# A change to a kernel

A Trainium2 kernel in raw Bass. Each change is traced through the code before it is run; then its result is given, and at the end why.

## The inputs

From the reference program:

~~~python
kernel_name = 'mk_adaln_attn_ffn_d1_seqx_r8_7fe160'
~~~

The reference program's inputs, by name, type and shape:

~~~text
x: float32 [128, 32, 512]
itok_B_0_15: int32 [128]
itok_B_8_3872: int32 [128]
L0_cond_weights: float32 [16, 32, 32]
L0_attn_Wq_c: float32 [192, 512]
L0_attn_bq_c: float32 [192]
L0_attn_Wq_up: float32 [6144, 192]
L0_attn_bq_up: float32 [6144]
L0_attn_Wkv_c: float32 [128, 512]
L0_attn_bkv_c: float32 [128]
L0_attn_Wkv_up: float32 [8192, 64]
L0_attn_bkv_up: float32 [8192]
L0_attn_Wo: float32 [512, 128]
L0_attn_bo: float32 [512]
L0_cond2_log_dt: float32 [32]
L0_cond2_C: float32 [32, 64, 2]
L0_cond2_log_A_real: float32 [32, 64]
L0_cond2_A_imag: float32 [32, 64]
L0_cond2_D: float32 [32]
L0_ffn_qweight: int32 [512, 384]
L0_ffn_weight_scale: float32 [512, 1]
L0_ffn_weight_zero_point: float32 [512, 1]
L0_ffn_bias: float32 [512]
~~~

## The kernel

This version passes the check below. Parts that the changes do not touch are left out, as marked.

~~~python
from contextlib import ExitStack
import math
import concourse.bass as bass
from concourse import mybir
F32 = mybir.dt.float32
F32R = mybir.dt.float32r
I32 = mybir.dt.int32
ALU = mybir.AluOpType
ACT = mybir.ActivationFunctionType
AX = mybir.AxisListType
P = 128
B, C, T = 128, 32, 512
NH = 32
QL, KVL, NOPE, ROPE, VH = 192, 64, 128, 64, 128
QH = NOPE + ROPE
NCOND = 16
NMODE = 64
TT = T // P
QUADS = NH // 4
NPAIR = NH // 2
SCALE = 1.0 / math.sqrt(QH)
HALF = T // 2
SB = 16
ST = SB * C
HT = ST // 2
NS = B // SB
GH = NH // 2
GP = GH // 2
NU = 2 * NS
MAGIC = 1.5 * 2.0 ** 23
# ... lines 31 to 34 left out
PI_HI = 6.28125
PI_MID = math.floor((2 * math.pi - PI_HI) * 2.0 ** 20) / 2.0 ** 20
PI_LO = 2 * math.pi - PI_HI - PI_MID
PI_IN = 3.1415925
LA, LC = 16, 32
KPAD = 127
KROW = KPAD + T + 1
class Memory:
    def __init__(self, nc):
        self.nc, self.ctx = nc, ExitStack()
    def sb(self, name, shape, dt=F32):
        return self.ctx.enter_context(self.nc.sbuf_tensor(name, shape, dt))
    def sem(self, name):
        return self.ctx.enter_context(self.nc.semaphore(name))
    def free(self):
        self.ctx.close()
def f(ap):
    return ap.bitcast(F32)
def exp_begun(dve, chain, x, k, poly):
    chain(dve.tensor_scalar(x, x, -87.0, 88.3, ALU.max, ALU.min))
    chain(dve.tensor_scalar(k, x, LOG2E, MAGIC, ALU.mult, ALU.add))
    chain(dve.tensor_scalar(k, k, MAGIC, None, ALU.subtract))
    chain(dve.scalar_tensor_tensor(out=x, in0=k, scalar=-LN2_HI, in1=x, op0=ALU.mult, op1=ALU.add))
    chain(dve.scalar_tensor_tensor(out=x, in0=k, scalar=-LN2_LO, in1=x, op0=ALU.mult, op1=ALU.add))
    chain(dve.tensor_scalar(poly, x, 1.0 / math.factorial(8), None, ALU.mult))
    for c in range(7, 3, -1):
        chain(dve.scalar_tensor_tensor(out=poly, in0=poly, scalar=1.0 / math.factorial(c), in1=x,
                                       op0=ALU.add, op1=ALU.mult))
def exp_ended(dve, chain, x, k, e2, poly):
    for c in range(3, 0, -1):
        chain(dve.scalar_tensor_tensor(out=poly, in0=poly, scalar=1.0 / math.factorial(c), in1=x,
                                       op0=ALU.add, op1=ALU.mult))
    chain(dve.tensor_scalar(e2, k, 127.0, None, ALU.add))
    chain(dve.tensor_scalar(e2, e2, 23, None, ALU.logical_shift_left))
    two_k = e2.bitcast(F32)
    chain(dve.scalar_tensor_tensor(out=k, in0=poly, scalar=1.0, in1=two_k, op0=ALU.add, op1=ALU.mult))
    chain(dve.tensor_tensor(poly, poly, two_k, ALU.mult))
    chain(dve.scalar_tensor_tensor(out=poly, in0=two_k, scalar=-1.0, in1=poly, op0=ALU.add, op1=ALU.add))
def reduce_angle(dve, chain, theta, k):
    chain(dve.tensor_scalar(k, theta, INV_2PI, MAGIC, ALU.mult, ALU.add))
    chain(dve.tensor_scalar(k, k, MAGIC, None, ALU.subtract))
    for part in (PI_HI, PI_MID, PI_LO):
        chain(dve.scalar_tensor_tensor(out=theta, in0=k, scalar=-part, in1=theta, op0=ALU.mult, op1=ALU.add))
    chain(dve.tensor_scalar(k, theta, INV_2PI, MAGIC, ALU.mult, ALU.add))
    chain(dve.tensor_scalar(k, k, MAGIC, -2 * math.pi, ALU.subtract, ALU.mult))
    chain(dve.tensor_tensor(theta, theta, k, ALU.add))
    chain(dve.tensor_scalar(theta, theta, -PI_IN, PI_IN, ALU.max, ALU.min))
class Map:
    def __init__(self, nc):
        self.nc, self.at = nc, -(-nc.sbuf_base // 32) * 32
    def room(self, nbytes):
        at, self.at = self.at, self.at + nbytes
        return at
    def tile(self, name, shape, dt=F32, at=None):
        n = 4 * math.prod(shape[1:])
        if at is None:
            at = self.room(-(-n // 32) * 32)
        return self.nc.alloc_sbuf_tensor_at(name, shape, dt, offset=at)
def build(nc, d, out):
    mem = Memory(nc)
    scratch_taps = nc.dram_tensor("taps_scratch", (C, KROW), F32, kind="Internal").ap()
    ps = mem.ctx.enter_context(nc.psum_tensor("ps", [P, 8, 512], F32))
    m = Map(nc)
    t = m.tile
    NL = 2 * LA + LC
    HC = 8
    ident = t("ident", [P, P])
    columns = t("columns", [P, 8])
    bq_c, bkv_c, bv_sum, l_pos = columns[:, 0:2], columns[:, 2:3], columns[:, 3:4], columns[:, 4:5]
# ... lines 104 to 112 left out
    kv = t("kv", [P, ST])
# ... lines 114 to 118 left out
    KB = 1024
# ... lines 120 to 146 left out
    o_sum = t("o_sum", [VH, C, B], at=o_at)
# ... lines 148 to 175 left out
    def small(name, shape, dt=F32):
        at = small_at[0]
        small_at[0] += -(-4 * math.prod(shape[1:]) // 32) * 32
        assert small_at[0] <= zl_at - 128
        return t(name, shape, dt, at=at)
# ... lines 181 to 193 left out
    R, RX = 6, 10
# ... lines 195 to 247 left out
    BT, BS, BZ, BO, BX = 0, 2, 4, 6, 7
    ZBANK = ((BZ, BZ + 1), (BS, BS + 1), (BT, BT + 1), (BX, BZ))
    SBANK = (BS, BS + 1, BT, BT + 1)
    LAT_BANK = (BO, BX) + (BO,) * (QUADS - 2)
    TURN_BANK = (BS, BZ)
    FFN_BANK = (BX, BS, BS + 1, BZ)
    LAST = NU - 1
    LAG = 3
# ... lines 256 to 262 left out
    def x_arrived(i):
        return (s["x1_loaded"], 16) if i == 1 else (s["x_loaded"], 16 * max(1, i))
    x_v = d["x"].rearrange("(g b) c t -> (b c) g t", b=4)
    def tiles(tile):
        return tile[:].rearrange("b (t j) -> b t j", t=TT)
    def backwards(tile):
        return tiles(tile)[:, :, ::-1]
    with nc.Block() as block:
        @block.sync
        def _(sp):
# ... lines 273 to 293 left out
            def load_x(i):
                sp.wait_ge(s["h_ready"], 2 * i)
                sp.dma_start(x_in[:], x_v[:, 2 * i:2 * i + 2, :]).then_inc(s["x_loaded"], 16)
            def load_latent(k):
                sp.wait_ge(s["ct_done"], 2 * k + 2)
                if k >= 1:
                    sp.wait_ge(s["z_ready"], 8 * k)
                else:
                    sp.wait_ge(s["c_zero"], 1)
                for b in range(4):
                    for half in range(2):
                        row = 64 * (b % 2) + 32 * half
                        sp.dma_start(f(c_tok[row:row + 32, :, b // 2:8:2, 64 * half:64 * half + 64]),
                                     f(ctok[32 * b:32 * b + 32, :, :, :])).then_inc(s["c_loaded"], 16)
            load_x(2)
            load_latent(0)
            load_x(3)
            for k in range(2, NS):
                load_x(2 * k)
                load_latent(k - 1)
                if k == 5:
                    sp.wait_ge(s["taps_done"], 3)
                    sp.dma_start(scratch_taps[:, KPAD:KPAD + T].rearrange("h (a c) -> a h c", a=LA),
                                 taps).then_inc(s["taps_stored"], 16)
                load_x(2 * k + 1)
            sp.wait_ge(s["q_ready"], 2 * NS)
            sp.dma_start(qw[:], d["L0_ffn_qweight"].rearrange("(t n) k -> n t k", n=P)).then_inc(s["ffn_in"], 16)
            sp.dma_start(zp[:], d["L0_ffn_weight_zero_point"].rearrange("(t n) a -> n (t a)", n=P),
                         allow_slow_non_contiguous=True).then_inc(s["ffn_in"], 16)
            sp.dma_start(len_i[:], d["itok_B_8_3872"].partition_broadcast(P)).then_inc(s["len_in"], 16)
            sp.wait_ge(s["h_ready"], 4 * NS)
            sp.dma_start(wo_raw[:], d["L0_attn_Wo"].rearrange("(t n) k -> n t k", n=P)).then_inc(s["wo_in"], 16)
            load_latent(NS - 1)
            sp.wait_ge(s["t_ready"], GH * LAST)
            row = lambda name: d[name].rearrange("n a -> (n a)").partition_broadcast(P)
# ... lines 329 to 336 left out
            def load_toep(c):
                src = bass.AP(scratch_taps.tensor, c * KROW, [[1, P], [1, T]])
                sp.dma_start(toep[c % R][:], src).then_inc(ring_toep[c % R], 16)
            def load(c):
                sp.wait_ge(s["conv_ready"], c - R + 1)
                load_toep(c)
                if c + RX - R < C:
                    load_x1(c + RX - R)
            def store(c):
                sp.wait_ge(s["res_done"], c + 1)
                sp.dma_start(out[:, c, :], res[c % 3][:]).then_inc(stored[c % 3], 16)
            def load_x1(c):
                sp.dma_start(x_s[c % RX][:], d["x"][:, c, :]).then_inc(ring_x[c % RX], 16)
# ... lines 350 to 363 left out
        def _(pool):
# ... lines 365 to 382 left out
            def gather(i):
                if i >= 4:
                    pool.wait_ge(s["mix_ready"], i - 1)
                for g in range(2):
                    pool.indirect_dma_start(gathered[i % 2][:, g, :], None,
                                            d["L0_cond_weights"].rearrange("s c e -> (s c) e"),
                                            bass.IndirectOffsetOnAxis(ap=row_of[:, 2 * i + g:2 * i + g + 1], axis=0)
                                            ).then_inc(gather_in[i % 2], 16)
            def mixing(i):
                pool.wait_ge(gather_in[i % 2], 32 * (i // 2))
                pool.wait_ge(s["h_ready"], 2 * i if i > 2 else 2)
                if i == 2:
                    pool.wait_ge(s["mix_ready"], 2)
                pool.tensor_tensor(mix[:].rearrange("p g (b e) -> p g b e", b=4),
                                   gathered[i % 2][:].unsqueeze(2).broadcast_to([P, 2, 4, C]),
                                   block_of[:].unsqueeze(1).unsqueeze(3).broadcast_to([P, 2, 4, C]),
                                   ALU.mult).then_inc(s["mix_ready"], 1)
# ... lines 400 to 419 left out
            def front_begun(u):
                if u % 2 == 0 and u + 2 < 2 * NS:
                    mixing(u + 2)
            def front_ended(u):
                if u % 2 == 0 and u + 2 < 2 * NS:
                    mixing(u + 3)
                    if u + 4 < 2 * NS:
                        gather(u + 4)
                        gather(u + 5)
            steps = [0]
            def chain(ins):
                steps[0] += 1
                ins.then_inc(s["pool_step"], 1)
                pool.wait_ge(s["pool_step"], steps[0])
            def prob_low(u, n):
                pool.wait_ge(s["ph_done"], 4 * u + n + 1)
                pool.tensor_tensor(flat(pT_low_of(u)[:, n]), flat(pT_of(u)[:, n]), f(flat(pT_high[:, n])),
                                   ALU.subtract).then_inc(s["pl_done"], 1)
            def decay(c):
                hs = slice(HC * c, HC * c + HC)
                pool.tensor_tensor(turns, by_h(0, hs), by_l(pos), ALU.mult).then_inc(s["decay_go"], 1)
            def decayed(c):
                hs = slice(HC * c, HC * c + HC)
                th, tu = th_of(hs), turns
                wide = lambda n: parT[:, n, hs].unsqueeze(2).broadcast_to([P, HC, LA])
                pool.wait_ge(s["decay_done"], c + 1)
                chain(pool.tensor_tensor(th, th, tu, ALU.mult))
                chain(pool.tensor_tensor(g_t[:, hs, :], g_t[:, hs, :], wide(2), ALU.mult))
                chain(pool.tensor_tensor(tu[:, :, 0, :], theta[:, hs, LA:2 * LA], wide(3), ALU.mult))
                chain(pool.tensor_tensor(g_t[:, hs, :], g_t[:, hs, :], tu[:, :, 0, :], ALU.add))
# ... lines 450 to 469 left out
            def with_bo(c):
                pool.wait_ge(ring_x[c % RX], 16 * (c // RX + 1))
                pool.tensor_tensor(x_s[c % RX][:], x_s[c % RX][:], bo[:], ALU.add).then_inc(s["xb_done"], 1)
# ... lines 473 to 489 left out
        def _(pe):
            def three(out, lh, ll, rh, rl, start=True, stop=True):
                pe.matmul(out, lh, rh, start=start, stop=False)
                pe.matmul(out, lh, rl, start=False, stop=False)
                return pe.matmul(out, ll, rh, start=False, stop=stop)
            def mixed_x(i):
                pe.wait_ge(*x_arrived(i))
                pe.wait_ge(s["mix_ready"], i + 1)
                if i >= 1:
                    pe.wait_ge(s["h_low_done"], 2 * i)
                else:
                    pe.wait_ge(s["wcT_done"], 3)
                if i >= 2:
                    pe.wait_ge(s["s_taken"], 4 * (2 * (i // 2)))
                x_t, mix_t = (x_in1, mix1) if i == 1 else (x_in, mix)
                for n in range(2):
                    for t_ in range(2):
                        for g in range(2):
                            tt = 2 * n + t_
                            o = t_ * HT + g * P
                            mm = pe.matmul(ps[:, BT + n, o:o + P], x_t[:, g, tt * P:(tt + 1) * P],
                                           mix_t[:, g, :], start=True, stop=True)
                    mm.then_inc(s["h_ready"], 1)
            def project(i):
                if i >= 1:
                    pe.wait_ge(s["kv_done"], i)
                    pe.wait_ge(s["q_done"], 2 * i)
                for k, out_ in ((2, ps[:, BZ, 0:HT]), (0, ps[:, BX, 0:HT]), (1, ps[:, BX, HT:2 * HT])):
                    for tt in range(TT):
                        if k == 2 and tt % 2 == 0:
                            pe.wait_ge(s["h_low_done"], 2 * i + tt // 2 + 1)
                        mm = three(out_, wcT_high[:, tt, k, :], wcT_low[:, tt, k, :],
                                   h_high[:, tt, :], h_low[:, tt, :], tt == 0, tt == TT - 1)
                    if k == 1:
                        mm.then_inc(s["q_ready"], 1)
                    if k == 2:
                        mm.then_inc(s["kv_ready"], 1)
            def turn_latent(i):
                pe.wait_ge(s["kv_done"], i + 1)
                if i >= 1:
                    pe.wait_ge(s["ct_done"], i)
                for g in range(2):
                    o = (i % 2) * HT + g * P
                    mm = pe.transpose(ps[:, BZ + 1, g * P:(g + 1) * P], kv[:, o:o + P], ident[:])
                mm.then_inc(s["ct_ready"], 1)
            def products(g):
# ... lines 536 to 543 left out
                if g >= 2:
                    taken = g - 1 if g == 2 else g
                    pe.wait_ge(s["lat_done"], taken)
                    pe.wait_ge(s["mb_done"], 2 * taken)
# ... lines 548 to 553 left out
            def turned_weights(g):
                pe.wait_ge(s["lat_done"], g + 1)
                if g >= 2:
                    pe.wait_ge(s["fold_done"], 2 * (g - 1))
                if g == 1:
                    pe.wait_ge(s["ct_done"], 2)
                if g == 6:
                    pe.wait_ge(s["s_taken"], 2)
                a, b = TURN_BANK[g % 2], TURN_BANK[g % 2] + 1
                for p in range(2):
                    for k, src in enumerate((lat[g % 2][:, p, :], wq_rope[:, 2 * g + p, :])):
                        for bank, cols, rows in ((a, src[:, 0:P], P), (b, src[:, P:QL], QL - P)):
                            heads = ps[0:rows, bank, p * 256:(p + 1) * 256].rearrange("q (e n) -> q e n", e=2)
                            mm = pe.transpose(heads[:, :, 64 * k:64 * k + 64], cols, ident[:])
                mm.then_inc(s["fold_ready"], 1)
            def values_weights(n):
                if n == 0:
                    pe.wait_ge(s["wv_in"], 16)
                    pe.wait_ge(s["lat_done"], 2)
                    pe.wait_ge(s["mb_done"], 4)
                else:
                    pe.wait_ge(s["wvT_done"], n)
                for p in range(4 * n, 4 * n + 4):
                    mm = pe.transpose(ps[:, BX, (p % 4) * P:(p % 4 + 1) * P],
                                      wv[:, 2 * p:2 * p + 2, :].rearrange("v h c -> v (h c)"), ident[:])
                mm.then_inc(s["wvT_ready"], 1)
            def turned_par():
                pe.wait_ge(s["par_ready"], 1)
                pe.wait_ge(s["lat_done"], QUADS)
                pe.wait_ge(s["mb_done"], 2 * QUADS)
                for n in range(4):
                    mm = pe.transpose(ps[:, BO, n * C:(n + 1) * C], par[:, n, :], ident[0:C, 0:C])
                mm.then_inc(s["par_turned"], 1)
            def fold(u, j0, j1):
                k, g = u // 2, u % 2
                if j0 == 0:
                    pe.wait_ge(s["q_high_done"], 4 * k + 4)
                    if u >= 2:
                        pe.wait_ge(s["zl_done"], 8 * (u - 1))
                    if u >= 1:
                        pe.wait_ge(s["s_taken"], 4 * u)
                def head(j):
                    return ps[:, BT + j % 2, :], (GH * g + j) // 4, slice((j % 4) * P, (j % 4 + 1) * P)
                def by_high(j):
                    if GH * u + j >= 2:
                        pe.wait_ge(s["qt_done"], GH * u + j - 1)
                    out_, q, cols = head(j)
                    if u < 2 and j % 4 == 0:
                        pe.wait_ge(s["fold_done"], 2 * q + 2)
                    pe.matmul(out_, m0_high[:, q, cols], q0_high[:], start=True, stop=False)
                    pe.matmul(out_, m0_low[:, q, cols], q0_high[:], start=False, stop=False)
                    pe.matmul(out_, m1[:, q, cols], q1_high[:], start=False, stop=False)
                def by_low(j):
                    out_, q, cols = head(j)
                    pe.matmul(out_, m0_high[:, q, cols], q0_low[:], start=False, stop=False)
                    pe.matmul(out_, m1[:, q, cols], q1_low[:], start=False, stop=True).then_inc(s["t_ready"], 1)
                for j in range(j0, j1, 2):
                    by_high(j)
                    if j == 0 and g == 0:
                        by_high(j + 1)
                        pe.wait_ge(s["q_done"], 4 * k + 4)
                        by_low(j)
                    else:
                        by_low(j)
                        by_high(j + 1)
                    by_low(j + 1)
            def scores(u, n):
                pe.wait_ge(s["qt_done"], GH * u + GH)
                if u == 0 and n == 0:
                    pe.wait_ge(s["fold_done"], 2 * QUADS - 4)
                if u == LAST:
                    pe.wait_ge(s["wfT_done"], 2 * TT)
                elif u >= 1:
                    pe.wait_ge(s["zl_done"], 8 * (u - 1) + 3 + n)
                for b in range(4):
                    tok = slice((4 * n + b) * C, (4 * n + b + 1) * C)
                    for half in range(2):
                        row = 64 * (b % 2) + 32 * half
                        mm = pe.matmul(ps[row:row + 32, SBANK[n], (b // 2) * 256:(b // 2 + 1) * 256],
                                       kv[:, tok], qt[:, half:GH:2, tok], start=True, stop=True)
                mm.then_inc(s["s_ready"], 1)
            def values(u, n):
                if n == 0:
                    pe.wait_ge(s["c_loaded"], 128 * (u // 2) + 128)
                    pe.wait_ge(s["ct_done"], min(2 * NS, 2 * ((u + 1) // 2) + 2))
                    if u == 0:
                        pe.wait_ge(s["wvT_done"], 4)
                        pe.wait_ge(s["fold_done"], 2 * QUADS)
                taken = 4 * (u + 2 if u == LAST - 1 else u + 1)
                if n == 1:
                    pe.wait_ge(s["s_taken"], taken)
                if n == 2:
                    pe.wait_ge(s["qt_done"], GH * min(u + 2, NU))
                    pe.wait_ge(s["s_taken"], taken)
                if n == 3:
                    pe.wait_ge(s["q_done"], min(4 * NS, 4 * ((u + 1) // 2) + 4))
                    pe.wait_ge(s["zl_done"], 8 * u + 1)
                    if u == 8:
                        pe.wait_ge(s["taps_done"], 2)
                pe.wait_ge(s["pl_done"], 4 * u + n + 1)
                for b in range(2):
                    cols = slice(b * 256, (b + 1) * 256)
                    for r, (x, p_) in enumerate(((0, pT_high), (1, pT_high), (0, pT_low_of(u)))):
                        for e in range(2):
                            rows = slice(64 * e, 64 * e + 64)
                            mm = pe.matmul(ps[:, ZBANK[n][e], cols], c_tok[rows, x, 2 * n + b, :],
                                           p_[rows, n, b, :, :].rearrange("p a n -> p (a n)"),
                                           start=(r == 0), stop=(r == 2))
                mm.then_inc(s["z_ready"], 1)
            def output(u, n):
                k, g = u // 2, u % 2
                if n == 0:
                    pe.wait_ge(s["zl_done"], 8 * u + 8)
                    if u == 0:
                        pe.wait_ge(s["parT_done"], 1)
                    if g == 0 and k >= 1:
                        pe.wait_ge(s["o_done"], k)
                for a in (2 * n, 2 * n + 1):
                    p = GP * g + a
                    mm = three(ps[:, BO, :], wvT_high[:, p, :], wvT_low[:, p, :],
                               z_high[:, :, a, :], z_low[:, :, a, :], p == 0, p == NPAIR - 1)
                if n == 3:
                    mm.then_inc(s["out_done"], 1)
            def tap_products(n):
                pe.wait_ge(s["gf_ready"], 1)
                if n == 0:
                    pe.wait_ge(s["q_done"], 20)
                else:
                    pe.wait_ge(s["taps_done"], 1)
                for h in range(16 * n, 16 * n + 16):
                    mm = pe.matmul(ps[0:LA, BX, (h % 16) * LC:(h % 16 + 1) * LC], g_t[:, h, :],
                                   theta[:, h, 2 * LA:NL], start=True, stop=True)
                mm.then_inc(s["taps_ready"], 1)
            def turned_ffn(k):
                pe.wait_ge(s["wf_ready"], TT)
                for n in range(TT):
                    mm = pe.transpose(ps[:, FFN_BANK[k], n * P:(n + 1) * P], wf[:, n, k * P:(k + 1) * P], ident[:])
                mm.then_inc(s["wfT_ready"], 1)
            def turned_wo():
                pe.wait_ge(s["wo_in"], 16)
                pe.wait_ge(s["wfT_done"], 2 * TT)
                for n in range(TT):
                    mm = pe.transpose(ps[:, BX, n * P:(n + 1) * P], wo_raw[:, n, :], ident[:])
                mm.then_inc(s["woT_ready"], 1)
            pe.wait_ge(s["cond_in"], 32)
            for g in range(4):
                pe.wait_ge(s["chooser_ready"], g + 1)
                for k in range(4):
                    mm = pe.matmul(ps[:, BZ + 1 + g // 2, C * g:C * g + C], chooser[g][:, k, :], cond_w[:, k, :],
                                   start=(k == 0), stop=(k == 3))
                mm.then_inc(s["first_mix"], 1)
# ... lines 705 to 718 left out
            mixed_x(1)
            turn_latent(0)
            project(1)
            turn_latent(1)
            pe.wait_ge(s["wk_in"], 16)
            products(0)
# ... lines 725 to 729 left out
            for g in range(4):
                fold(0, 4 * g, 4 * g + 4)
                products(g + 3)
                turned_weights(g + 2)
                values_weights(g)
            products(7)
            for n in range(4):
                scores(0, n)
            for u in range(1, NU):
                for j in range(4):
                    fold(u, 4 * j, 4 * j + 4)
                    if u == 1 and j < 2:
                        turned_weights(6 + j)
                    if u == LAST:
                        turned_ffn(j)
                if u == 1:
                    turned_par()
                if u == LAST:
                    for n in range(4):
                        scores(u, n)
                for n in range(4):
                    values(u - 1, n)
                if u < LAST:
                    for n in range(4):
                        scores(u, n)
                output(u - 1, 0)
                i = u + 1
                if u % 2 == 1 and i < 2 * NS:
                    mixed_x(i)
                    output(u - 1, 1)
                    project(i)
                    output(u - 1, 2)
                    mixed_x(i + 1)
                    turn_latent(i)
                    output(u - 1, 3)
                    project(i + 1)
                    turn_latent(i + 1)
                else:
                    output(u - 1, 1)
                    if u == 8:
                        tap_products(0)
                    if u == LAST:
                        turned_wo()
                    output(u - 1, 2)
                    output(u - 1, 3)
                    if u == 8:
                        tap_products(1)
            for n in range(4):
                values(LAST, n)
            for n in range(4):
                output(LAST, n)
            def attention_out(c):
                q, g, j = c % 2, (c // 4) % 2, c % 4
# ... lines 783 to 792 left out
            def turned(c):
                q = c % 2
                pe.wait_ge(s["x1_done"], c + 1)
                if c >= 2:
                    pe.wait_ge(s["x1T_done"], c - 1)
                else:
                    pe.wait_ge(s["s_taken"], 4 * NU)
                for t_ in range(TT):
                    mm = pe.transpose(ps[:, 2 + q, t_ * P:(t_ + 1) * P], x1[q][:, t_ * P:(t_ + 1) * P], ident[:])
                mm.then_inc(s["b_ready"], 1)
            def convolved(c):
                q = c % 2
                pe.wait_ge(s["x1T_done"], c + 1)
                pe.wait_ge(ring_toep[c % R], 16 * (c // R + 1))
                if c >= 2:
                    pe.wait_ge(s["y_done"], c - 1)
                for e in range(TT):
                    mm = pe.matmul(ps[:, 4 + q, e * P:T], toep[c % R][:, e * P:(e + 1) * P],
                                   x1T[q][:, 0:TT - e, :].rearrange("p t b -> p (t b)"), start=(e == 0),
                                   stop=(e == TT - 1))
                mm.then_inc(s["conv_ready"], 1)
            def projected(c):
                q = c % 2
                pe.wait_ge(s["yl_done"], c + 1)
                if c >= 1:
                    pe.wait_ge(s["f_taken"], c)
                    pe.wait_ge(s["sum_taken"], c)
                else:
                    pe.wait_ge(s["o_done"], NS)
                    pe.wait_ge(s["woT_done"], 1)
                    pe.wait_ge(s["one_ready"], 2)
                for k in range(TT):
                    for part in (y_high[q], y_low[q]):
                        first, last = k == 0 and part is y_high[q], k == TT - 1 and part is y_low[q]
                        pe.matmul(ps[:, 6, 0:HALF], part[:, k, :], wfT_a[:, k, :], start=first, stop=last)
                        mm = pe.matmul(ps[:, 7, 0:HALF + 2], part[:, k, :], wfT_b[:, k, :], start=first, stop=last)
                mm.then_inc(s["f_ready"], 1)
            for c in range(C + LAG):
# ... lines 831 to 839 left out
        def _(act):
# ... lines 841 to 847 left out
            act.dma_start(bq_c[64:P, 1:2], col(d["L0_attn_bq_c"][P:QL])).then_inc(s["bias_in"], 16)
            act.dma_start(bkv_c[:], col(d["L0_attn_bkv_c"])).then_inc(s["bias_in"], 16)
            def mixed_high(i):
                for n in range(2):
                    act.wait_ge(s["h_ready"], 2 * i + n + 1)
                    act.copy(h_high[:, 2 * n:2 * n + 2, :].rearrange("p a n -> p (a n)"),
                             ps[:, BT + n, :]).then_inc(s["h_high_done"], 1)
            def projected(i):
                cols = slice((i % 2) * HT, (i % 2 + 1) * HT)
                if i == 0:
                    act.wait_ge(s["bias_in"], 16 * 6)
                act.wait_ge(s["kv_ready"], i + 1)
                act.activation(kv[:, cols], ps[:, BZ, 0:HT], ACT.Identity, bias=bkv_c[:, 0:1]).then_inc(s["kv_done"], 1)
                act.wait_ge(s["q_ready"], i + 1)
                act.activation(q0_high[:, cols], ps[:, BX, 0:HT], ACT.Identity,
                               bias=bq_c[:, 0:1]).then_inc(s["q_high_done"], 1)
                act.activation(q1_high[:, cols], ps[:, BX, HT:2 * HT], ACT.Identity,
                               bias=bq_c[:, 1:2]).then_inc(s["q_high_done"], 1)
            def latent(i):
                act.wait_ge(s["ct_ready"], i + 1)
                if i >= 2:
                    act.wait_ge(s["c_loaded"], 128 * (i // 2))
                act.copy(ctok[:, 0, 2 * (i % 2):2 * (i % 2) + 2, :],
                         ps[:, BZ + 1, 0:2 * P].rearrange("p (g c) -> p g c", g=2)[:, :, 0:64]).then_inc(s["ct_high_done"], 1)
            def lat_taken(g):
                act.wait_ge(s["lat_ready"], g + 1)
                if g >= 2:
                    act.wait_ge(s["fold_ready"], g - 1)
                act.copy(lat[g % 2][:], ps[:, LAT_BANK[g], 0:2 * QL + 2].rearrange("p (a c) -> p a c", a=2)[:, :, 0:QL]
                         ).then_inc(s["lat_done"], 1)
            def weights_high(g):
                a, b = TURN_BANK[g % 2], TURN_BANK[g % 2] + 1
                act.wait_ge(s["fold_ready"], g + 1)
                act.copy(m0_high[:, g, :], ps[:, a, :]).then_inc(s["fold_high"], 1)
                act.copy(m1[0:64, g, :], ps[0:64, b, :]).then_inc(s["fold_high"], 1)
            def angle_sin(c):
                act.wait_ge(s["turn_go"], c + 1)
                act.activation(theta[:, HC * c:HC * c + HC, :], theta[:, HC * c:HC * c + HC, :],
                               ACT.Sin).then_inc(s["turn_sin"], 1)
            def decay_exp(c):
                act.wait_ge(s["decay_go"], c + 1)
                act.activation(turns, turns, ACT.Exp).then_inc(s["decay_done"], 1)
            def fold(u, j0, j1):
                if u == 0 and j0 == 0:
                    act.wait_ge(s["wcT_ready"], 3)
                    act.wait_ge(s["taps_stored"], 16)
                    act.wait_ge(s["bias_done"], 2)
                for j in range(j0, j1):
                    h = GH * (u % 2) + j
                    if u < 2 and j % 4 == 0:
                        act.wait_ge(s["mb_done"], 2 * (h // 4) + 2)
                    act.wait_ge(s["t_ready"], GH * u + j + 1)
                    act.activation(qt[:, j, :], ps[:, BT + j % 2, :], ACT.Identity,
                                   bias=m_bias[:, h:h + 1]).then_inc(s["qt_done"], 1)
            def soft(u, n):
                act.wait_ge(s["sub_done"], 4 * u + n + 1)
                act.activation(flat(sc_of(u)[:, n]), flat(sc_of(u)[:, n]), ACT.Exp, scale=SCALE).then_inc(s["exp_done"], 1)
            def prob(u, n):
                act.wait_ge(s["turn_done"], 4 * u + n + 1)
                act.copy(flat(pT_high[:, n]), flat(pT_of(u)[:, n])).then_inc(s["ph_done"], 1)
            def values(u, n):
                act.wait_ge(s["z_ready"], 4 * u + n + 1)
                if u == 0 and n == 0:
                    act.wait_ge(s["fold_ready"], QUADS)
                    act.wait_ge(s["h_ready"], 4)
                    act.wait_ge(s["par_turned"], 1)
                for e in range(2):
                    act.copy(z_high[:, n].rearrange("p a (b e c) -> p e b a c", b=2, e=2)[:, e],
                             ps[:, ZBANK[n][e], :].rearrange("p (b a c) -> p b a c", b=2, a=GP)
                             ).then_inc(s["zh_done"], 1)
            def output(k):
                act.wait_ge(s["out_done"], 2 * k + 2)
                if k == 3:
                    act.wait_ge(s["gf_ready"], 1)
                if k == 4:
                    act.wait_ge(s["taps_ready"], 2)
                    act.wait_ge(s["taps_stored"], 32)
                act.activation(o_sum[:, :, 16 * k:16 * k + 16].rearrange("p c b -> p b c"),
                               ps[:, BO, :].rearrange("p (b c) -> p b c", b=16), ACT.Identity,
                               bias=bv_sum[:, 0:1]).then_inc(s["o_done"], 1)
            def ffn_high(k):
                act.wait_ge(s["wfT_ready"], k + 1)
                if k == 0:
                    act.wait_ge(s["t_ready"], GH * LAST)
                act.copy(wfT_a[:, k, :], ps[:, FFN_BANK[k], 0:HALF]).then_inc(s["wfT_done"], 1)
                act.copy(wfT_b[:, k, 0:HALF], ps[:, FFN_BANK[k], HALF:T]).then_inc(s["wfT_done"], 1)
            def wo_high():
                act.wait_ge(s["woT_ready"], 1)
                act.copy(woT_high[:], ps[:, BX, :]).then_inc(s["woT_high_done"], 1)
            act.wait_ge(s["const_ready"], 2)
            act.copy(warm[:], ones[:])
# ... lines 939 to 943 left out
            mixed_high(1)
            latent(0)
            projected(1)
            latent(1)
            lat_taken(0)
            lat_taken(1)
# ... lines 950 to 956 left out
            for g in range(4):
                fold(0, 4 * g, 4 * g + 4)
                lat_taken(g + 3)
                weights_high(g + 2)
                act.wait_ge(s["wvT_ready"], g + 1)
                act.copy(wvT_high[:, 4 * g:4 * g + 4, :].rearrange("p a n -> p (a n)"),
                         ps[:, BX, :]).then_inc(s["wvT_high_done"], 1)
            lat_taken(7)
            for n in range(2):
                fold(1, 4 * n, 4 * n + 2)
                soft(0, 2 * n)
                fold(1, 4 * n + 2, 4 * n + 4)
                soft(0, 2 * n + 1)
                weights_high(6 + n)
            prob(0, 0)
            fold(1, 8, 12)
            prob(0, 1)
            prob(0, 2)
            fold(1, 12, 16)
            prob(0, 3)
            for u in range(1, NU):
                for n in range(4 if u >= 2 else 0):
                    fold(u, 4 * n, 4 * n + 4)
                    prob(u - 1, n)
                    if u == 6:
                        angle_sin(n)
                    if u == 7:
                        decay_exp(n)
                    if u % 2 == 1 and u >= 3 and n == 0:
                        output((u - 3) // 2)
                    if u == LAST:
                        ffn_high(n)
                if u == LAST:
                    for n in range(4):
                        values(u - 1, n)
                    for n in range(4):
                        soft(u, n)
                    wo_high()
                    continue
# ... lines 996 to 998 left out
                if u % 2 == 1 and i < 2 * NS:
                    mixed_high(i)
                    soft(u, 0)
                    projected(i)
                    soft(u, 1)
                    mixed_high(i + 1)
                    latent(i)
                    soft(u, 2)
                    projected(i + 1)
                    soft(u, 3)
                    latent(i + 1)
                else:
                    for n in range(4):
                        soft(u, n)
            for n in range(4):
                prob(LAST, n)
            for n in range(4):
                values(LAST, n)
            output(NS - 1)
            def split(g):
                if g >= 2:
                    act.wait_ge(s["a_ready"], 4 * (g - 1))
                if g == 0:
                    act.wait_ge(s["o_done"], NS)
                act.copy(o_high[g % 2][:], o_sum[:, 4 * g:4 * g + 4, :]).then_inc(s["oh_done"], 1)
            split(0)
            for c in range(C + LAG):
                if c % 4 == 1 and c // 4 + 1 < C // 4:
                    split(c // 4 + 1)
                if 0 <= c - 1 < C:
                    q = (c - 1) % 2
                    act.wait_ge(s["b_ready"], c)
                    if c - 1 >= 2:
# ... lines 1032 to 1040 left out
        def _(dve):
# ... lines 1042 to 1044 left out
            def chain(ins):
                steps[0] += 1
                ins.then_inc(s["step"], 1)
                dve.wait_ge(s["step"], steps[0])
            def mixed_low(i):
                for n in range(2):
                    dve.wait_ge(s["h_high_done"], 2 * i + n + 1)
                    dve.tensor_tensor(h_low[:, 2 * n:2 * n + 2, :].rearrange("p a n -> p (a n)"), ps[:, BT + n, :],
                                      f(h_high[:, 2 * n:2 * n + 2, :].rearrange("p a n -> p (a n)")),
                                      ALU.subtract).then_inc(s["h_low_done"], 1)
            def projected(i):
                cols = slice((i % 2) * HT, (i % 2 + 1) * HT)
                dve.wait_ge(s["q_high_done"], 2 * i + 2)
                for k, (hi, lo) in enumerate(((q0_high, q0_low), (q1_high, q1_low))):
                    dve.scalar_tensor_tensor(out=lo[:, cols], in0=ps[:, BX, k * HT:(k + 1) * HT],
                                             scalar=bq_c[:, k:k + 1], in1=f(hi[:, cols]), op0=ALU.add,
                                             op1=ALU.subtract).then_inc(s["q_done"], 1)
            def latent(i):
                dve.wait_ge(s["ct_high_done"], i + 1)
                g = slice(2 * (i % 2), 2 * (i % 2) + 2)
                dve.tensor_tensor(ctok[:, 1, g, :], ps[:, BZ + 1, 0:2 * P].rearrange("p (g c) -> p g c", g=2)[:, :, 0:64],
                                  f(ctok[:, 0, g, :]), ALU.subtract).then_inc(s["ct_done"], 1)
            def weights_low(g):
                a, b = TURN_BANK[g % 2], TURN_BANK[g % 2] + 1
                dve.wait_ge(s["fold_high"], 2 * g + 2)
                dve.tensor_tensor(m0_low[:, g, :], ps[:, a, :], f(m0_high[:, g, :]),
                                  ALU.subtract).then_inc(s["fold_done"], 1)
                dve.tensor_tensor(m1[64:P, g, :], ps[0:64, b, :], f(m1[0:64, g, :]),
                                  ALU.subtract).then_inc(s["fold_done"], 1)
            def take_scores(u, n):
                dve.wait_ge(s["s_ready"], 4 * u + n + 1)
                dve.transpose(flat(sc_of(u)[:, n]), ps[:, SBANK[n], :]).then_inc(s["s_taken"], 1)
            def below_max(u, n):
                dve.wait_ge(s["s_taken"], 4 * u + n + 1)
                dve.tensor_reduce(row_stat[:, n, :], rows(u, n), AX.X, ALU.max).then_inc(s["max_done"], 1)
                dve.wait_ge(s["max_done"], 4 * u + n + 1)
                dve.tensor_tensor(rows(u, n), rows(u, n), wide(row_stat[:, n, :]), ALU.subtract).then_inc(s["sub_done"], 1)
            def normalised(u, n):
                dve.wait_ge(s["exp_done"], 4 * u + n + 1)
                dve.tensor_reduce(row_stat[:, n, :], rows(u, n), AX.X, ALU.add).then_inc(s["sum_done"], 1)
                dve.wait_ge(s["sum_done"], 4 * u + n + 1)
                dve.reciprocal(row_stat[:, n, :], row_stat[:, n, :]).then_inc(s["inv_done"], 1)
                dve.wait_ge(s["inv_done"], 4 * u + n + 1)
                dve.tensor_tensor(rows(u, n), rows(u, n), wide(row_stat[:, n, :]), ALU.mult).then_inc(s["norm_done"], 1)
                dve.wait_ge(s["norm_done"], 4 * u + n + 1)
                if n == 0 and 1 <= u < LAST:
                    dve.wait_ge(s["out_done"], u)
                dve.transpose(flat(pT_of(u)[:, n]), flat(sc_of(u)[:, n])).then_inc(s["turn_done"], 1)
            def values(u, n):
                for e in range(2):
                    dve.wait_ge(s["zh_done"], 8 * u + 2 * n + e + 1)
                    part = lambda tile: tile[:, n].rearrange("p a (b e c) -> p e b a c", b=2, e=2)[:, e]
                    dve.tensor_tensor(part(z_low), ps[:, ZBANK[n][e], :].rearrange("p (b a c) -> p b a c", b=2, a=GP),
                                      f(part(z_high)), ALU.subtract).then_inc(s["zl_done"], 1)
            def angle(c):
                hs = slice(HC * c, HC * c + HC)
                th, tu = th_of(hs), turns
                chain(dve.tensor_tensor(th, by_h(1, hs), by_l(pos), ALU.mult))
                chain(dve.scalar_tensor_tensor(out=tu, in0=th, scalar=INV_2PI, in1=by_l(quarter), op0=ALU.mult,
                                               op1=ALU.add))
                chain(dve.tensor_scalar(tu, tu, MAGIC, None, ALU.add))
                chain(dve.tensor_scalar(tu, tu, MAGIC, None, ALU.subtract))
                for part in (PI_HI, PI_MID, PI_LO):
                    chain(dve.scalar_tensor_tensor(out=th, in0=tu, scalar=-part, in1=th, op0=ALU.mult, op1=ALU.add))
                chain(dve.scalar_tensor_tensor(out=th, in0=by_l(quarter), scalar=2 * math.pi, in1=th, op0=ALU.mult,
                                               op1=ALU.add))
                chain(dve.tensor_scalar(tu, th, INV_2PI, MAGIC, ALU.mult, ALU.add))
                chain(dve.tensor_scalar(tu, tu, MAGIC, -2 * math.pi, ALU.subtract, ALU.mult))
                chain(dve.tensor_tensor(th, th, tu, ALU.add))
                chain(dve.tensor_scalar(th, th, -PI_IN, PI_IN, ALU.max, ALU.min))
                dve.sem_inc(s["turn_go"], 1)
            def bias_part(g):
                dve.wait_ge(s["lat_done"], g + 1)
                for e in range(2):
                    dve.tensor_copy(m_bias[0:64, 4 * g + e:4 * g + 4:2],
                                    ps[64 * e:64 * e + 64, LAT_BANK[g], QL:2 * QL + 2:QL + 1]).then_inc(s["mb_done"], 1)
            def values_low(n):
                dve.wait_ge(s["wvT_high_done"], n + 1)
                dve.tensor_tensor(wvT_low[:, 4 * n:4 * n + 4, :].rearrange("p a n -> p (a n)"), ps[:, BX, :],
                                  f(wvT_high[:, 4 * n:4 * n + 4, :].rearrange("p a n -> p (a n)")),
                                  ALU.subtract).then_inc(s["wvT_done"], 1)
            def taps_taken(n):
                dve.wait_ge(s["taps_ready"], n + 1)
                dve.tensor_copy(taps[:, 16 * n:16 * n + 16, :],
                                ps[0:LA, BX, :].rearrange("a (h c) -> a h c", c=LC)).then_inc(s["taps_done"], 1)
            dve.wait_ge(s["cond_in"], 32)
            for b in range(4):
# ... lines 1132 to 1236 left out
            weights_low(7)
            for n in range(1, 4):
                normalised(0, n)
            dve.wait_ge(s["par_turned"], 1)
            dve.tensor_copy(parT[:].rearrange("p a h -> p (a h)"), ps[:, BO, 0:4 * C]).then_inc(s["parT_done"], 1)
            for u in range(1, NU):
                if u == 2:
                    dve.wait_ge(s["parT_done"], 1)
                    dve.wait_ge(s["ssm_const"], 5)
                if 2 <= u < 6:
                    angle(u - 2)
                if u == LAST - 1:
                    dve.wait_ge(s["ffn_in"], 32)
                    dve.wait_ge(s["len_in"], 16)
                    chain(dve.tensor_scalar(zr[:], zp[:], 0.0, 63.0, ALU.max, ALU.min))
                    chain(dve.tensor_scalar(zr[:], zr[:], MAGIC, None, ALU.add))
                    chain(dve.tensor_scalar(zr[:], zr[:], MAGIC, None, ALU.subtract))
                    pk = qw[:].rearrange("p t (g e) -> p t g e", e=3)
                    for k in range(TT):
# ... lines 1256 to 1277 left out
                if u == LAST:
# ... lines 1279 to 1288 left out
                    dve.wait_ge(s["woT_high_done"], 1)
                    dve.tensor_tensor(woT_low[:], ps[:, BX, :], f(woT_high[:]), ALU.subtract).then_inc(s["woT_done"], 1)
                    normalised(u, 3)
                    continue
# ... lines 1293 to 1297 left out
                if u % 2 == 1 and i < 2 * NS:
                    mixed_low(i)
                    below_max(u, 0)
                    projected(i)
                    below_max(u, 1)
                    mixed_low(i + 1)
                    latent(i)
                    below_max(u, 2)
                    projected(i + 1)
                    below_max(u, 3)
                    latent(i + 1)
                else:
                    for n in range(4):
                        below_max(u, n)
                    if u == 8:
                        taps_taken(0)
                for n in range(4):
                    normalised(u, n)
                if u == 8:
                    taps_taken(1)
# ... lines 1318 to 1321 left out
            def split(g):
                dve.wait_ge(s["oh_done"], g + 1)
                dve.tensor_tensor(o_low[g % 2][:], o_sum[:, 4 * g:4 * g + 4, :], f(o_high[g % 2][:]),
                                  ALU.subtract).then_inc(s["ol_done"], 1)
            split(0)
            for c in range(C + LAG):
                if c < C:
# ... lines 1329 to 1334 left out
                    dve.tensor_tensor(backwards(x1[q]), ps[:, q, :].rearrange("b (t j) -> b t j", t=TT),
                                      tiles(x_s[c % RX]), ALU.add).then_inc(s["x1_done"], 1)
                if c % 4 == 1 and c // 4 + 1 < C // 4:
                    split(c // 4 + 1)
                if 0 <= c - 2 < C:
# ... lines 1340 to 1361 left out
NAMES = ["x", "itok_B_0_15", "itok_B_8_3872", "L0_cond_weights", "L0_attn_Wq_c", "L0_attn_bq_c", "L0_attn_Wq_up",
# ... lines 1363 to 1365 left out
def kernel(**inputs):
# ... lines 1367 to 1371 left out
    for name in NAMES:
        a = np.ascontiguousarray(inputs[name])
        arrays[f"in_{name}"] = a
        d[name] = nc.dram_tensor(f"in_{name}", a.shape, mybir.dt.from_np(a.dtype), kind="ExternalInput").ap()
    out = nc.dram_tensor("out_0", (B, C, T), F32, kind="ExternalOutput").ap()
# ... lines 1377 to 1379 left out
~~~

## The check

Each version is built for the chip and then run in the instruction-level simulator with its race detector on. The run must end, and the outputs must be finite and agree with the reference within bounds. A version can fail by a data race, a semaphore race, a deadlock, NaN or inf, wrong values, a read of memory that it has not written, or a refusal by the build. The simulator fills memory that was never written with NaN and refuses most reads of bytes that still belong to an earlier tile.

## Change 1, to the kernel above

~~~diff
--- before.py
+++ after.py
@@ -316,7 +316,7 @@
                     sp.dma_start(scratch_taps[:, KPAD:KPAD + T].rearrange("h (a c) -> a h c", a=LA),
                                  taps).then_inc(s["taps_stored"], 16)
                 load_x(2 * k + 1)
-            sp.wait_ge(s["q_ready"], 2 * NS)
+            sp.wait_ge(s["kv_ready"], 2 * NS)
             sp.dma_start(qw[:], d["L0_ffn_qweight"].rearrange("(t n) k -> n t k", n=P)).then_inc(s["ffn_in"], 16)
             sp.dma_start(zp[:], d["L0_ffn_weight_zero_point"].rearrange("(t n) a -> n (t a)", n=P),
                          allow_slow_non_contiguous=True).then_inc(s["ffn_in"], 16)
@@ -514,9 +514,9 @@
                 if i >= 1:
                     pe.wait_ge(s["kv_done"], i)
                     pe.wait_ge(s["q_done"], 2 * i)
-                for k, out_ in ((2, ps[:, BZ, 0:HT]), (0, ps[:, BX, 0:HT]), (1, ps[:, BX, HT:2 * HT])):
+                for k, out_ in ((0, ps[:, BX, 0:HT]), (1, ps[:, BX, HT:2 * HT]), (2, ps[:, BZ, 0:HT])):
                     for tt in range(TT):
-                        if k == 2 and tt % 2 == 0:
+                        if k == 0 and tt % 2 == 0:
                             pe.wait_ge(s["h_low_done"], 2 * i + tt // 2 + 1)
                         mm = three(out_, wcT_high[:, tt, k, :], wcT_low[:, tt, k, :],
                                    h_high[:, tt, :], h_low[:, tt, :], tt == 0, tt == TT - 1)
@@ -667,7 +667,7 @@
                     if u == 0:
                         pe.wait_ge(s["parT_done"], 1)
                     if g == 0 and k >= 1:
-                        pe.wait_ge(s["o_done"], k)
+                        pe.wait_ge(s["o_done"], 2 * k)
                 for a in (2 * n, 2 * n + 1):
                     p = GP * g + a
                     mm = three(ps[:, BO, :], wvT_high[:, p, :], wvT_low[:, p, :],
@@ -737,7 +737,12 @@
                 scores(0, n)
             for u in range(1, NU):
                 for j in range(4):
-                    fold(u, 4 * j, 4 * j + 4)
+                    if j == 0 and u % 2 == 0:
+                        fold(u, 0, 2)
+                        turn_latent(u + 1)
+                        fold(u, 2, 4)
+                    else:
+                        fold(u, 4 * j, 4 * j + 4)
                     if u == 1 and j < 2:
                         turned_weights(6 + j)
                     if u == LAST:
@@ -763,7 +768,6 @@
                     turn_latent(i)
                     output(u - 1, 3)
                     project(i + 1)
-                    turn_latent(i + 1)
                 else:
                     output(u - 1, 1)
                     if u == 8:
@@ -818,7 +822,7 @@
                     pe.wait_ge(s["f_taken"], c)
                     pe.wait_ge(s["sum_taken"], c)
                 else:
-                    pe.wait_ge(s["o_done"], NS)
+                    pe.wait_ge(s["o_done"], 2 * NS)
                     pe.wait_ge(s["woT_done"], 1)
                     pe.wait_ge(s["one_ready"], 2)
                 for k in range(TT):
@@ -856,13 +860,13 @@
                 cols = slice((i % 2) * HT, (i % 2 + 1) * HT)
                 if i == 0:
                     act.wait_ge(s["bias_in"], 16 * 6)
-                act.wait_ge(s["kv_ready"], i + 1)
-                act.activation(kv[:, cols], ps[:, BZ, 0:HT], ACT.Identity, bias=bkv_c[:, 0:1]).then_inc(s["kv_done"], 1)
                 act.wait_ge(s["q_ready"], i + 1)
                 act.activation(q0_high[:, cols], ps[:, BX, 0:HT], ACT.Identity,
                                bias=bq_c[:, 0:1]).then_inc(s["q_high_done"], 1)
                 act.activation(q1_high[:, cols], ps[:, BX, HT:2 * HT], ACT.Identity,
                                bias=bq_c[:, 1:2]).then_inc(s["q_high_done"], 1)
+                act.wait_ge(s["kv_ready"], i + 1)
+                act.activation(kv[:, cols], ps[:, BZ, 0:HT], ACT.Identity, bias=bkv_c[:, 0:1]).then_inc(s["kv_done"], 1)
             def latent(i):
                 act.wait_ge(s["ct_ready"], i + 1)
                 if i >= 2:
@@ -915,15 +919,16 @@
                     act.copy(z_high[:, n].rearrange("p a (b e c) -> p e b a c", b=2, e=2)[:, e],
                              ps[:, ZBANK[n][e], :].rearrange("p (b a c) -> p b a c", b=2, a=GP)
                              ).then_inc(s["zh_done"], 1)
-            def output(k):
+            def output(k, n):
                 act.wait_ge(s["out_done"], 2 * k + 2)
                 if k == 3:
                     act.wait_ge(s["gf_ready"], 1)
                 if k == 4:
                     act.wait_ge(s["taps_ready"], 2)
                     act.wait_ge(s["taps_stored"], 32)
-                act.activation(o_sum[:, :, 16 * k:16 * k + 16].rearrange("p c b -> p b c"),
-                               ps[:, BO, :].rearrange("p (b c) -> p b c", b=16), ACT.Identity,
+                first = 16 * k + 8 * n
+                act.activation(o_sum[:, :, first:first + 8].rearrange("p c b -> p b c"),
+                               ps[:, BO, n * HT:(n + 1) * HT].rearrange("p (b c) -> p b c", b=8), ACT.Identity,
                                bias=bv_sum[:, 0:1]).then_inc(s["o_done"], 1)
             def ffn_high(k):
                 act.wait_ge(s["wfT_ready"], k + 1)
@@ -976,14 +981,25 @@
             prob(0, 3)
             for u in range(1, NU):
                 for n in range(4 if u >= 2 else 0):
-                    fold(u, 4 * n, 4 * n + 4)
-                    prob(u - 1, n)
+                    if n == 0 and u % 2 == 0:
+                        fold(u, 0, 2)
+                        latent(u + 1)
+                        soft(u - 1, 3)
+                        fold(u, 2, 4)
+                        prob(u - 1, 0)
+                    elif n == 3:
+                        fold(u, 12, 14)
+                        prob(u - 1, 3)
+                        fold(u, 14, 16)
+                    else:
+                        fold(u, 4 * n, 4 * n + 4)
+                        prob(u - 1, n)
                     if u == 6:
                         angle_sin(n)
                     if u == 7:
                         decay_exp(n)
-                    if u % 2 == 1 and u >= 3 and n == 0:
-                        output((u - 3) // 2)
+                    if u % 2 == 1 and u >= 3 and n < 2:
+                        output((u - 3) // 2, n)
                     if u == LAST:
                         ffn_high(n)
                 if u == LAST:
@@ -1005,8 +1021,6 @@
                     latent(i)
                     soft(u, 2)
                     projected(i + 1)
-                    soft(u, 3)
-                    latent(i + 1)
                 else:
                     for n in range(4):
                         soft(u, n)
@@ -1014,12 +1028,13 @@
                 prob(LAST, n)
             for n in range(4):
                 values(LAST, n)
-            output(NS - 1)
+            output(NS - 1, 0)
+            output(NS - 1, 1)
             def split(g):
                 if g >= 2:
                     act.wait_ge(s["a_ready"], 4 * (g - 1))
                 if g == 0:
-                    act.wait_ge(s["o_done"], NS)
+                    act.wait_ge(s["o_done"], 2 * NS)
                 act.copy(o_high[g % 2][:], o_sum[:, 4 * g:4 * g + 4, :]).then_inc(s["oh_done"], 1)
             split(0)
             for c in range(C + LAG):
@@ -1243,6 +1258,8 @@
                 if u == 2:
                     dve.wait_ge(s["parT_done"], 1)
                     dve.wait_ge(s["ssm_const"], 5)
+                if u % 2 == 0:
+                    latent(u + 1)
                 if 2 <= u < 6:
                     angle(u - 2)
                 if u == LAST - 1:
@@ -1305,7 +1322,6 @@
                     below_max(u, 2)
                     projected(i + 1)
                     below_max(u, 3)
-                    latent(i + 1)
                 else:
                     for n in range(4):
                         below_max(u, n)
~~~

### Trace

1. The hunks, in order.
- SP: the wait before the `qw`/`zp`/`len_i` loads becomes `kv_ready >= 16`.
- PE `project`: order q0, q1 (bank BX=7), then kv (bank BZ=4); the `h_low_done` wait moves to `k == 0`.
- PE `output`: `o_done >= 2 * k`, bank BO=6.
- PE loop: for even u, `turn_latent(u + 1)` (bank BZ+1=5) moves between `fold(u, 0, 2)` and `fold(u, 2, 4)`; the old call goes.
- PE tail `projected`: `o_done >= 16`.
- ACT `projected`: q copies first, kv copy last.
- ACT `output(k, n)`: two halves of bank 6, two `o_done` increments.
- ACT loop: for even u, `latent(u + 1)` and `soft(u - 1, 3)` follow `fold(u, 0, 2)`; `prob(u - 1, 3)` splits the last fold; `output` at n=0,1.
- ACT: old `soft(u, 3)` and `latent(i + 1)` removed; two final outputs; `split` waits 16.
- DVE: `latent(u + 1)` moves to the top of even u, ahead of `angle`.

2. `project` order. The first matmuls now write bank 7 behind `q_done >= 2i` and the `h_low_done` waits. Before, they stood behind the same waits plus one kv group. `kv_ready` is now the last increment, and the Trainium skill, "TensorE: Matmul & The Clock Gate", states that matmuls complete in program order. So `kv_ready >= 16` covers every read of `wcT` and `h` in `project(15)`, as `q_ready >= 16` did. This holds.

3. Bank 4 against its next PE writer. ACT's kv copy is now last in `projected(i + 1)`. The next writer of bank 4 is `values(u, 0)`, which waits `ct_done >= 2 * ((u + 1) // 2) + 2`. For u=1 that is 4, so DVE `latent(3)`, then `ct_high_done` 4, `ct_ready` 4, and `turn_latent(3)` with `kv_done >= 4`. The chain still covers it. Bank 7 is covered by `q_done` in `values(u, 3)`.

4. `o_done` counts. Each k gives two increments. PE needs `2k` at u-index 2k, and the total is 2·8 = 16, matching both final waits. Shapes: HT = 256 columns viewed with `b=8` give c=32, against `o_sum[:, :, first:first + 8]`, 8 by 32. For k=7, n=1, `first` = 120 and the slice ends at 128. Both halves sit behind `out_done >= 2k + 2`. PE `output(2k, 0)` comes late in loop u=2k+1, after ACT's n<2 of that loop. No cycle forms here.

5. Call counts of the moved pieces. The old branch ran for u = 1, 3, …, 13 with `i + 1` = 3, …, 15, where `i = u + 1` is printed for PE and its ACT/DVE lines are left out. The new calls run for u = 2, …, 14 with `u + 1` = 3, …, 15, and `soft(u - 1, 3)` for 1, …, 13. The counts and their order match. At u=15 the LAST path keeps all four softs.

6. Does the new order deadlock? Trip u=2.
- PE `fold(2, 0, 2)` needs `q_high_done >= 8` and `q_done >= 8` from `projected(3)`, `zl_done >= 8`, `s_taken >= 8` and `qt_done >= 31, 32`. All come from loop 1 or earlier.
- ACT ends loop 1 at `projected(3)`, runs `fold(2, 0, 2)`, then `latent(3)`. That needs `ct_ready >= 4`, given by `turn_latent(3)` after `kv_done >= 4` and `ct_done >= 3`.
- It also needs `c_loaded >= 128`, given by `load_latent(0)`, and PE passed that wait in `values(0, 0)`.
- `soft(1, 3)` needs `sub_done >= 8`, from `below_max(1, 3)`, which needs nothing from ACT.
- DVE `normalised(1, 3)` waits `exp_done >= 8`, gets it after ACT's `latent(3)`, and then DVE runs `latent(3)`.
- PE `fold(2, 2, 4)` needs `qt_done >= 33, 34`, already given.

At u=14, `latent(15)` needs `c_loaded >= 896` from `load_latent(6)`, which needs `ct_done >= 14` and `z_ready >= 48`, both from loop 13 or earlier. `load_latent(7)` needs `z_ready >= 56` and feeds `values(14, 0)` in loop 15. Every wait is met.

7. Bank 5, the moved `turn_latent(u + 1)` write. Earlier readers are DVE `latent(u)`, closed by `ct_done >= i`, and the `values(u - 2, 0)` copies, closed by `zl_done >= 8 * (u - 1)` in `fold(u, 0, 2)`. The next writer, `values(u - 1, 0)`, waits `ct_done >= u + 2`, which is DVE `latent(u + 1)`. The read of `kv` columns 256:512 precedes ACT's next write there (`projected(u + 3)`), which waits on a later PE increment. Bank 5 is ordered on both sides.

8. `angle` at u=2..5. `latent(3)` now precedes `angle(0)` on DVE and touches only `ctok` and bank 5. `ctok` against the SP read is held by `c_loaded >= 128 * (i // 2)` on ACT, unchanged.

9. The removed PE call carried `pe.wait_ge(s["kv_done"], i + 1)`, which stood before the next `fold(u, 0, ·)`. `fold` writes banks 0 and 1 and reads `q0/q1` behind `q_high_done` and `q_done`, and does not touch `kv`. Banks 0 and 1 were last read by `mixed_low`, passed in `project`. Losing that wait exposes nothing in `fold`.

10. What did `soft(u, 3)` stand before on ACT? It formerly preceded `fold(u + 1, 0, 4)`, whose activations write `qt[:, j, :]`. Now `qt[:, 0:2]` is written first. Readers of `qt` are PE `scores(u, ·)`, which finish before the `t_ready` increment ACT waits on. Whether `sc_of(u)` shares bytes with `qt` is in the lines left out.

11. `row_stat[:, n, :]` and `sc_of(u)[:, 3]`. `soft(1, 3)` writes in place after `sub_done >= 8`, and `normalised(1, 3)` reads after `exp_done >= 8`. The order of `exp_done` increments stays 5, 6, 7, 8. `prob(1, 0)` needs `turn_done >= 5`, which needs `out_done >= 1` from PE `output(0, 3)` in loop 1. No gap appears.

12. `prob(u - 1, 3)` one half-step earlier. It writes `pT_high[:, 3]` after `turn_done >= 4(u - 1) + 4`. The earlier reader, PE `values(u - 2, 3)`, precedes `fold(u, ·)`, whose `t_ready` ACT has awaited. For even u, `turn_done` comes from `normalised(u - 1, 3)`, which follows `soft(u - 1, 3)` earlier on the same ACT queue. At u=15, PE `fold(15, 12, 16)` needs `qt_done` up to 254, given by ACT's `fold(15, 12, 14)`, and `turned_ffn(3)` follows. The wait resolves without a cycle.

13. Bank 7 in the first `project` calls. `project(1)` follows `turn_latent(0)` and waits `q_done >= 2`. `products(0)` writes bank 6, and `products(1)` writes `LAT_BANK[1]` = 7, with its first lines left out. `turn_latent(1)` waits `kv_done >= 2`, which is now issued after the q copies. That wait does not cover DVE's bank-7 reads in either version. `project(0)` now writes bank 7 first; any earlier use of that bank would be in the lines left out.

14. PSUM flags. The groups for q0 and q1 share bank 7 but run one after the other, so the second `start` clears bits only after the first group ends. The Trainium skill, "PSUM — Partial Sum Buffer", says the data stays. ACT reads bank 7 after `q_ready` while PE writes bank 4, a different bank, so no collision arises.

15. Weighing. No printed line shows an unordered access, a miscount or a cycle. The riskiest new access is the later `turn_latent(u + 1)` write to bank 5, closed by `ct_done >= i`, by `zl_done >= 8 * (u - 1)` and by the `ct_done` wait in `values(u - 1, 0)`. What remains open is aliasing and the DVE order in the lines left out. The version is expected to pass.

Verdict before the run: it passes the check (chance of passing: 72 in 100).

### Result

The version passed the check. It also gave the right result on a Trainium2 chip.

## Why change 1 passed

A near version failed with a data race:

~~~text
RaceCondition: Single-core race (core 0)
WRITE(qw_134) without proper synchronization with prior op READ(wcT_high_71) which is PE instruction #3407, but this WRITE is only synchronized with PE instructions through #3405. The current op is SDMA packets on HWDGE queue of SP (qSPDynamicHW) engines 0,1,2,3,4,5,6,7,8,9,10,11,12,13,14,15 (#86 on engine 0).
Prior Instruction I-5229 :  PE Matmult out=[dt.float32@ps_set+2048:[[4096, 128], [1, 256]]] in=[dt.float32r@h_low_70_set:[[1024, 128], [1, 256]], dt.float32r@wcT_high_71_set+256:[[1536, 128], [1, 128]]] start_tensor_calc=False stop_tensor_calc=False tile_size=(128, 128) tile_position=(0, 0) 
[cut]
~~~

From that version to this one:

~~~diff
--- before.py
+++ after.py
@@ -317,5 +317,5 @@
                                  taps).then_inc(s["taps_stored"], 16)
                 load_x(2 * k + 1)
-            sp.wait_ge(s["q_ready"], 2 * NS)
+            sp.wait_ge(s["kv_ready"], 2 * NS)
             sp.dma_start(qw[:], d["L0_ffn_qweight"].rearrange("(t n) k -> n t k", n=P)).then_inc(s["ffn_in"], 16)
             sp.dma_start(zp[:], d["L0_ffn_weight_zero_point"].rearrange("(t n) a -> n (t a)", n=P),
~~~

The weakest place is the SP load into `qw[:]`. The near version's message pairs WRITE(qw_134) with READ(wcT_high_71), so `qw` lies on bytes of `wcT_high`; the allocation lines are left out.

In the passing kernel, `sp.wait_ge(s["q_ready"], 2 * NS)` protected that load, because `project` ran k = 2, 0, 1 and `q_ready` rode on its last matmul. The change runs k = 0, 1, 2, so `q_ready` fires with the 12 kv matmuls (4 × 3) still to come, and eight of those read `wcT_high[:, tt, 2, :]`, the other four `wcT_low`.

The named instruction fits: its output `ps_set+2048` is bank 4 (`BZ`, 4 × 512), its operand `wcT_high_71_set+256` is k = 2 at tt = 0, and its moving operand is `h_low`, the second matmul of `three`. That is #3407, two past #3405, likely the matmul that carried `q_ready`.

The rule, from the code and the message: a write over a buffer must be ordered behind its last reader, here by a wait on the increment of that reader or of a later matmul. `sp.wait_ge(s["kv_ready"], 2 * NS)` does so, since `kv_ready` reaches 16 on the last matmul of `project(15)`. The Trainium skill, "TensorE: Matmul & The Clock Gate", states that matmuls finish in program order, so that one increment covers all earlier reads.

The trace in hindsight. Step 2 decided it: `kv_ready >= 16` covers every `wcT` read of `project(15)`. It did not name `qw` as the writer over `wcT_high`; the message supplies that pair.

Steps 5, 10 and 13 rested on left-out lines: the value of `i` on ACT and DVE, aliasing of `sc_of(u)` with `qt`, and the early uses of bank 7. Step 6 assumed the order of left-out ACT and DVE lines. Its remark that `below_max(1, 3)` needs nothing from ACT holds for that function's own waits only: on the DVE queue it follows `projected(3)`, which waits `q_high_done >= 8`, and ACT gives that before `latent(3)`. Step 12's `qt_done` 254 holds, but the left-out DVE path at `LAST` went untraced. The race detector's pass settles the aliasing and ordering doubts for the checker; the chip run separately gave the right result.

To carry over. When a change reorders matmul groups that each increment their own semaphore, find every wait that used the formerly last increment to mean "all operands are read", such as a DMA that reuses the operand's SBUF bytes, and check that it now waits on the increment that comes last.
